# Attention stage: where the five remainder products of an image sit in PSUM, and the waits of the tensor engine that go with it

A Trainium2 kernel in raw Bass, reviewed for correctness before it was run.

## The reference

~~~python
import numpy as np
import jax
import jax.numpy as jnp
def _softmax(x, axis=-1):
    return jax.nn.softmax(x, axis=axis)
def _gelu(x):
    return jax.nn.gelu(x, approximate=True)
def _silu(x):
    return jax.nn.silu(x)
def _sigmoid(x):
    return jax.nn.sigmoid(x)
def _layernorm(x, axis=-1, eps=1e-05):
    m = jnp.mean(x, axis=axis, keepdims=True)
    v = jnp.var(x, axis=axis, keepdims=True)
    return (x - m) / jnp.sqrt(v + eps)
def _scatter_add(tgt, idx, src, axis=0):
    return tgt.at[idx].add(src)
def _segment_sum(src, seg, n):
    return jax.ops.segment_sum(src, seg, n)
kernel_name = 'mk_early_fusion_embed_d1_tok_img768_r4_2223f8'
def setup_inputs(seed: int=0):
    np.random.seed(seed)
    _w = jnp.asarray
    def _rec_inputs():
        import jax
        import jax.numpy as jnp
        _rk = jax.random.key(seed)
        x = -0.000222058 + 0.999998 * jax.random.normal(jax.random.fold_in(_rk, 1), (32, 3, 84, 84), jnp.float32)
        x_txt = jax.random.randint(jax.random.fold_in(_rk, 51), (32, 128), 0, 12563, jnp.int32)
        return (x, x_txt)
    x, x_txt = _rec_inputs()
    def _L0_tok_setup():
        import jax, jax.numpy as jnp
        import numpy as np
        from jax import lax
        HIDDEN = 192
        C_IN = 3
        PATCH = 16
        SIDE = 32
        NUM_PATCHES = SIDE * SIDE
        def _position_ids(nb_h, nb_w):
            boundaries = np.arange(1.0 / SIDE, 1.0, 1.0 / SIDE, dtype=np.float32)
            frac_h = np.arange(0.0, 1.0 - 1e-06, 1.0 / nb_h, dtype=np.float32)
            frac_w = np.arange(0.0, 1.0 - 1e-06, 1.0 / nb_w, dtype=np.float32)
            bh = np.searchsorted(boundaries, frac_h, side='right')
            bw = np.searchsorted(boundaries, frac_w, side='right')
            return jnp.asarray((bh[:, None] * SIDE + bw).reshape(-1), dtype=jnp.int32)
        key = jax.random.key(seed)
        k1, k2, k3 = jax.random.split(key, 3)
        pixel_values = jax.random.normal(k1, (32, C_IN, 128, 128), dtype=jnp.float32)
        conv_w = jax.random.normal(k2, (HIDDEN, C_IN, PATCH, PATCH), dtype=jnp.float32) * 0.02
        conv_b = jnp.zeros((HIDDEN,), dtype=jnp.float32)
        pos_table = jax.random.normal(k3, (NUM_PATCHES, HIDDEN), dtype=jnp.float32) * 0.02
        return {'pixel_values': pixel_values, 'conv_w': conv_w, 'conv_b': conv_b, 'pos_table': pos_table}
    _L0_tok_all = _L0_tok_setup()
    _L0_tok_in = {k: v for k, v in _L0_tok_all.items() if k in ('conv_w', 'conv_b', 'pos_table')}
    del _L0_tok_all
    def _L0_txt_setup():
        import jax, jax.numpy as jnp
        import numpy as np
        VOCAB, N_TURNS, OUT_DIM, POLY_DEG, MAX_POS = (50257, 8, 192, 4, 512)
        B, S = (16, 512)
        LN_EPS = 1e-12
        key = jax.random.key(seed)
        k1, k2, k3, k4 = jax.random.split(key, 4)
        turns = jax.random.randint(k1, (VOCAB, N_TURNS), -10, 11).astype(jnp.float32)
        poly_coeffs = jax.random.normal(k2, (N_TURNS, POLY_DEG + 1, OUT_DIM), dtype=jnp.float32) * 0.02
        pos_table = jax.random.normal(k3, (MAX_POS, OUT_DIM), dtype=jnp.float32) * 0.02
        ln_gamma = jnp.ones((OUT_DIM,), dtype=jnp.float32)
        ln_beta = jnp.zeros((OUT_DIM,), dtype=jnp.float32)
        input_ids = jax.random.randint(k4, (B, S), 0, VOCAB)
        return {'turns': turns, 'poly_coeffs': poly_coeffs, 'pos_table': pos_table, 'ln_gamma': ln_gamma, 'ln_beta': ln_beta, 'input_ids': input_ids}
    _L0_txt_all = _L0_txt_setup()
    _L0_txt_in = {k: v for k, v in _L0_txt_all.items() if k in ('turns', 'poly_coeffs', 'pos_table', 'ln_gamma', 'ln_beta')}
    del _L0_txt_all
    def _L0_attn_setup():
        import jax, jax.numpy as jnp
        import numpy as np
        ALPHA = 0.35
        BITS_A = 8
        BITS_W = 8
        BITS_S = 4
        NUM_HEADS = 12
        def round_ln(x):
            y = jnp.floor(jnp.log2(x))
            up = x - 2.0 ** y > 2.0 ** (y + 1.0) - x
            return y + up.astype(x.dtype)
        def fq_act(x, bits=BITS_A):
            xmin = x.min()
            xmax = x.max()
            scale = jnp.maximum((xmax - xmin) / (2.0 ** bits - 1.0), 1e-08)
            zp = jnp.round(-xmin / scale)
            q = jnp.clip(jnp.round(x / scale) + zp, 0.0, 2.0 ** bits - 1.0)
            return ((q - zp) * scale, scale)
        def fq_weight(w, bits=BITS_W):
            wmax = jnp.maximum(jnp.abs(w).max(axis=1, keepdims=True), 1e-08)
            scale = wmax / (2.0 ** (bits - 1) - 1.0)
            q = jnp.clip(jnp.round(w / scale), -2.0 ** (bits - 1), 2.0 ** (bits - 1) - 1.0)
            return q * scale
        def _int_polynomial(x_int, sf):
            c0, c1, c2 = (0.35815147, 0.96963238, 1.0)
            b_int = jnp.floor(c1 / c0 / sf)
            c_int = jnp.floor(c2 / c0 / (sf * sf))
            z = x_int * (x_int + b_int) + c_int
            return (z, c0 * sf * sf)
        def _int_exp(x_int, sf):
            ln2 = -0.6931
            n = 30.0
            x0_int = jnp.floor(ln2 / sf)
            x_int = jnp.maximum(x_int, n * x0_int)
            qf = jnp.floor(x_int / x0_int)
            r = x_int - x0_int * qf
            exp_int, exp_sf = _int_polynomial(r, sf)
            exp_int = jnp.maximum(jnp.floor(exp_int * 2.0 ** (n - qf)), 0.0)
            return (exp_int, exp_sf / 2.0 ** n)
        def log_int_softmax(x, sf, bits=BITS_S):
            x_int = x / sf
            x_int = x_int - x_int.max(axis=-1, keepdims=True)
            exp_int, _ = _int_exp(x_int, sf)
            exp_sum = exp_int.sum(axis=-1, keepdims=True)
            BIG = 2.0 ** 31
            ratio = jnp.where(exp_int > 0.0, exp_sum / jnp.maximum(exp_int, 1.0), BIG)
            softmax_out = jnp.round(ratio)
            rounds = round_ln(jnp.maximum(softmax_out, 1.0))
            mask = rounds >= 2.0 ** bits
            qlog = jnp.clip(rounds, 0.0, 2.0 ** bits - 1.0)
            return jnp.where(mask, 0.0, 2.0 ** (-qlog))
        key = jax.random.key(seed)
        ks = jax.random.split(key, 5)
        B, N, C = (64, 197, 192)
        return {'x': jax.random.normal(ks[0], (B, N, C), jnp.float32), 'qkv_w': jax.random.normal(ks[1], (3 * C, C), jnp.float32) * 0.02, 'qkv_b': jax.random.normal(ks[2], (3 * C,), jnp.float32) * 0.02, 'proj_w': jax.random.normal(ks[3], (C, C), jnp.float32) * 0.02, 'proj_b': jax.random.normal(ks[4], (C,), jnp.float32) * 0.02}
    _L0_attn_all = _L0_attn_setup()
    _L0_attn_in = {k: v for k, v in _L0_attn_all.items() if k in ('qkv_w', 'qkv_b', 'proj_w', 'proj_b')}
    del _L0_attn_all
    def _L0_ffn_setup():
        import jax, jax.numpy as jnp
        import numpy as np
        B, T, H, F, E = (128, 32, 192, 768, 3)
        key = jax.random.key(seed)
        ks = jax.random.split(key, 4)
        s = 0.02
        return {'x': jax.random.normal(ks[0], (B, T, H), jnp.float32), 'Wg': jax.random.normal(ks[1], (E, H), jnp.float32) * s, 'W1': jax.random.normal(ks[2], (E, H, F), jnp.float32) * s, 'b1': jnp.zeros((E, F), jnp.float32), 'W2': jax.random.normal(ks[3], (E, F, H), jnp.float32) * s, 'b2': jnp.zeros((E, H), jnp.float32)}
    _L0_ffn_all = _L0_ffn_setup()
    _L0_ffn_in = {k: v for k, v in _L0_ffn_all.items() if k in ('Wg', 'W1', 'b1', 'W2', 'b2')}
    del _L0_ffn_all
    return {'x': x, 'x_txt': x_txt, 'L0_tok_conv_w': _L0_tok_in['conv_w'], 'L0_tok_conv_b': _L0_tok_in['conv_b'], 'L0_tok_pos_table': _L0_tok_in['pos_table'], 'L0_txt_turns': _L0_txt_in['turns'], 'L0_txt_poly_coeffs': _L0_txt_in['poly_coeffs'], 'L0_txt_pos_table': _L0_txt_in['pos_table'], 'L0_txt_ln_gamma': _L0_txt_in['ln_gamma'], 'L0_txt_ln_beta': _L0_txt_in['ln_beta'], 'L0_attn_qkv_w': _L0_attn_in['qkv_w'], 'L0_attn_qkv_b': _L0_attn_in['qkv_b'], 'L0_attn_proj_w': _L0_attn_in['proj_w'], 'L0_attn_proj_b': _L0_attn_in['proj_b'], 'L0_ffn_Wg': _L0_ffn_in['Wg'], 'L0_ffn_W1': _L0_ffn_in['W1'], 'L0_ffn_b1': _L0_ffn_in['b1'], 'L0_ffn_W2': _L0_ffn_in['W2'], 'L0_ffn_b2': _L0_ffn_in['b2']}
def reference(x, x_txt, L0_tok_conv_w, L0_tok_conv_b, L0_tok_pos_table, L0_txt_turns, L0_txt_poly_coeffs, L0_txt_pos_table, L0_txt_ln_gamma, L0_txt_ln_beta, L0_attn_qkv_w, L0_attn_qkv_b, L0_attn_proj_w, L0_attn_proj_b, L0_ffn_Wg, L0_ffn_W1, L0_ffn_b1, L0_ffn_W2, L0_ffn_b2):
    import jax
    import jax.numpy as jnp
    def _L0_tok_ref(pixel_values, conv_w, conv_b, pos_table):
        import jax, jax.numpy as jnp
        import numpy as np
        from jax import lax
        HIDDEN = 192
        C_IN = 3
        PATCH = 16
        SIDE = 32
        NUM_PATCHES = SIDE * SIDE
        def _position_ids(nb_h, nb_w):
            boundaries = np.arange(1.0 / SIDE, 1.0, 1.0 / SIDE, dtype=np.float32)
            frac_h = np.arange(0.0, 1.0 - 1e-06, 1.0 / nb_h, dtype=np.float32)
            frac_w = np.arange(0.0, 1.0 - 1e-06, 1.0 / nb_w, dtype=np.float32)
            bh = np.searchsorted(boundaries, frac_h, side='right')
            bw = np.searchsorted(boundaries, frac_w, side='right')
            return jnp.asarray((bh[:, None] * SIDE + bw).reshape(-1), dtype=jnp.int32)
        B, _, H, W = pixel_values.shape
        nb_h, nb_w = (H // PATCH, W // PATCH)
        patches = lax.conv_general_dilated(pixel_values, conv_w, window_strides=(PATCH, PATCH), padding='VALID', dimension_numbers=('NCHW', 'OIHW', 'NCHW'))
        patches = patches + conv_b[None, :, None, None]
        embeddings = patches.reshape(B, HIDDEN, nb_h * nb_w).transpose(0, 2, 1)
        pos_ids = _position_ids(nb_h, nb_w)
        pos_emb = pos_table[pos_ids]
        return embeddings + pos_emb[None, :, :]
    def _L0_txt_ref(turns, poly_coeffs, pos_table, ln_gamma, ln_beta, input_ids):
        import jax, jax.numpy as jnp
        import numpy as np
        VOCAB, N_TURNS, OUT_DIM, POLY_DEG, MAX_POS = (50257, 8, 192, 4, 512)
        B, S = (16, 512)
        LN_EPS = 1e-12
        b, s = input_ids.shape
        x = turns[input_ids]
        powers = x[..., None] ** jnp.arange(POLY_DEG + 1, dtype=x.dtype)
        emb = jnp.einsum('bstp,tpd->bsd', powers, poly_coeffs)
        emb = emb + pos_table[:s][None, :, :]
        mu = jnp.mean(emb, axis=-1, keepdims=True)
        var = jnp.mean(jnp.square(emb - mu), axis=-1, keepdims=True)
        out = (emb - mu) * jax.lax.rsqrt(var + LN_EPS) * ln_gamma + ln_beta
        return out
    def _L0_attn_ref(x, qkv_w, qkv_b, proj_w, proj_b):
        import jax, jax.numpy as jnp
        import numpy as np
        ALPHA = 0.35
        BITS_A = 8
        BITS_W = 8
        BITS_S = 4
        NUM_HEADS = 12
        def round_ln(x):
            y = jnp.floor(jnp.log2(x))
            up = x - 2.0 ** y > 2.0 ** (y + 1.0) - x
            return y + up.astype(x.dtype)
        def fq_act(x, bits=BITS_A):
            xmin = x.min()
            xmax = x.max()
            scale = jnp.maximum((xmax - xmin) / (2.0 ** bits - 1.0), 1e-08)
            zp = jnp.round(-xmin / scale)
            q = jnp.clip(jnp.round(x / scale) + zp, 0.0, 2.0 ** bits - 1.0)
            return ((q - zp) * scale, scale)
        def fq_weight(w, bits=BITS_W):
            wmax = jnp.maximum(jnp.abs(w).max(axis=1, keepdims=True), 1e-08)
            scale = wmax / (2.0 ** (bits - 1) - 1.0)
            q = jnp.clip(jnp.round(w / scale), -2.0 ** (bits - 1), 2.0 ** (bits - 1) - 1.0)
            return q * scale
        def _int_polynomial(x_int, sf):
            c0, c1, c2 = (0.35815147, 0.96963238, 1.0)
            b_int = jnp.floor(c1 / c0 / sf)
            c_int = jnp.floor(c2 / c0 / (sf * sf))
            z = x_int * (x_int + b_int) + c_int
            return (z, c0 * sf * sf)
        def _int_exp(x_int, sf):
            ln2 = -0.6931
            n = 30.0
            x0_int = jnp.floor(ln2 / sf)
            x_int = jnp.maximum(x_int, n * x0_int)
            qf = jnp.floor(x_int / x0_int)
            r = x_int - x0_int * qf
            exp_int, exp_sf = _int_polynomial(r, sf)
            exp_int = jnp.maximum(jnp.floor(exp_int * 2.0 ** (n - qf)), 0.0)
            return (exp_int, exp_sf / 2.0 ** n)
        def log_int_softmax(x, sf, bits=BITS_S):
            x_int = x / sf
            x_int = x_int - x_int.max(axis=-1, keepdims=True)
            exp_int, _ = _int_exp(x_int, sf)
            exp_sum = exp_int.sum(axis=-1, keepdims=True)
            BIG = 2.0 ** 31
            ratio = jnp.where(exp_int > 0.0, exp_sum / jnp.maximum(exp_int, 1.0), BIG)
            softmax_out = jnp.round(ratio)
            rounds = round_ln(jnp.maximum(softmax_out, 1.0))
            mask = rounds >= 2.0 ** bits
            qlog = jnp.clip(rounds, 0.0, 2.0 ** bits - 1.0)
            return jnp.where(mask, 0.0, 2.0 ** (-qlog))
        B, N, C = x.shape
        H = NUM_HEADS
        hd = C // H
        attn_scale = hd ** (-0.5)
        gmax = jnp.maximum(jnp.abs(x).max(axis=(0, 1)), 1e-08)
        wmax = jnp.maximum(jnp.abs(qkv_w).max(axis=0), 1e-08)
        cs = gmax ** ALPHA / wmax ** (1.0 - ALPHA)
        cs = 2.0 ** round_ln(cs)
        x_s = x / cs[None, None, :]
        w_s = qkv_w * cs[None, :]
        xq, _ = fq_act(x_s)
        wq = fq_weight(w_s)
        h = jnp.einsum('bnc,mc->bnm', xq, wq) + qkv_b
        h, _ = fq_act(h)
        qkv = h.reshape(B, N, 3, H, hd).transpose(2, 0, 3, 1, 4)
        q, k, v = (qkv[0], qkv[1], qkv[2])
        attn = jnp.einsum('bhnd,bhmd->bhnm', q, k) * attn_scale
        attn, a_scale = fq_act(attn)
        attn = log_int_softmax(attn, a_scale)
        out = jnp.einsum('bhnm,bhmd->bhnd', attn, v)
        out = out.transpose(0, 2, 1, 3).reshape(B, N, C)
        out, _ = fq_act(out)
        pw = fq_weight(proj_w)
        out = jnp.einsum('bnc,mc->bnm', out, pw) + proj_b
        out, _ = fq_act(out)
        return out
    def _L0_ffn_ref(x, Wg, W1, b1, W2, b2):
        import jax, jax.numpy as jnp
        import numpy as np
        B, T, H, F, E = (128, 32, 192, 768, 3)
        scores = jax.nn.softmax(jnp.mean(x, axis=1) @ Wg.T, axis=-1)
        _, idx = jax.lax.top_k(scores, 1)
        sel = idx[:, 0]
        h = jax.nn.gelu(jnp.einsum('bth,ehf->betf', x, W1) + b1[None, :, None, :], approximate=False)
        y = jnp.einsum('betf,efh->beth', h, W2) + b2[None, :, None, :]
        w = scores * jax.nn.one_hot(sel, E, dtype=scores.dtype)
        out = jnp.einsum('beth,be->bth', y, w)
        return out
    h = _L0_tok_ref(x, L0_tok_conv_w, L0_tok_conv_b, L0_tok_pos_table)
    h = jnp.concatenate([h, _L0_txt_ref(L0_txt_turns, L0_txt_poly_coeffs, L0_txt_pos_table, L0_txt_ln_gamma, L0_txt_ln_beta, x_txt)], axis=1)
    h = h + _L0_attn_ref(_layernorm(h, axis=-1), L0_attn_qkv_w, L0_attn_qkv_b, L0_attn_proj_w, L0_attn_proj_b)
    h = h + _L0_ffn_ref(_layernorm(h, axis=-1), L0_ffn_Wg, L0_ffn_W1, L0_ffn_b1, L0_ffn_W2, L0_ffn_b2)
    return h
_drawn_inputs = setup_inputs
def setup_inputs(seed=0):
    import zlib
    import numpy as np
    out = dict(_drawn_inputs(seed))
    spreads = {'L0_tok_conv_b': (0.0, 0.1),
     'L0_txt_ln_gamma': (1.0, 0.2),
     'L0_txt_ln_beta': (0.0, 0.1),
     'L0_ffn_b1': (0.0, 0.666),
     'L0_ffn_b2': (0.0, 0.1)}
    factors = {'L0_tok_pos_table': 6.754,
     'L0_txt_pos_table': 200.0,
     'L0_attn_qkv_b': 8.0,
     'L0_attn_proj_b': 2.85,
     'L0_ffn_Wg': 200.0}
    for name, (base, spread) in spreads.items():
        noise = np.random.default_rng([zlib.crc32(name.encode()), seed]).standard_normal(out[name].shape)
        drawn = base * np.exp(spread * noise) if base else spread * noise
        out[name] = jnp.asarray(drawn.astype(out[name].dtype))
    for name, factor in factors.items():
        out[name] = (out[name] * factor).astype(out[name].dtype)
    return out
~~~

## The kernel before

This version passed the check below.

Parts that the change does not touch are left out, as marked.

~~~python
from contextlib import ExitStack
import numpy as np
import concourse.bass as bass
from concourse import mybir
ALU = mybir.AluOpType
ACT = mybir.ActivationFunctionType
F32 = mybir.dt.float32
BF16 = mybir.dt.bfloat16
F16 = mybir.dt.float16
I16 = mybir.dt.int16
U8, U16 = mybir.dt.uint8, mybir.dt.uint16
I32 = mybir.dt.int32
AX = mybir.AxisListType.X
RMAX = bass.bass_isa.ReduceOp.max
P = 128
B, NI, NT = 32, 25, 128
N = NI + NT
T = B * N
IW = N - 32
ID = 32 - NI
C = 192
CK = (128, 64)
G = B // 4
NTILE = B + G
H, HD = 12, 16
HT = H // 4
RT = H + HT
E, FF = 3, 768
KI = 6
FT = FF // P
BIG = 3.0e38
LEVELS = 255.0
ROUND = 12582912.0
EXPONENT = -8388608
LN2 = float(np.log(2.0))
V_UNIT = 2.0 ** 40
P_UNIT = 2.0 ** 111 / V_UNIT
PARTS = 3
WORD = 1024
NUDGE = 2.0 ** -13
SHARE = float(np.float32(4.0 / 9.0 * (1.0 + 2.0 ** -23)))
LOWER = 2.0 ** -64
RANKS = 255.5 * 128 + 0.5 - 128.0 * (254 - 64)
LAST, FIRST = 241.0 * 128, 16.0 * 128
def ds(start, size):
    return bass.ds(start, size)
class Ctx:
# ... lines 48 to 51 left out
    def sb(self, name, shape, dt=F32, stack=None):
        return (stack or self.stack).enter_context(self.nc.sbuf_tensor(name, shape, dt))
    def ps(self, name, shape, dt=F32, stack=None):
        return (stack or self.stack).enter_context(self.nc.psum_tensor(name, shape, dt))
    def sem(self, name):
        return self.stack.enter_context(self.nc.semaphore(name))
def embed(k, m):
    nc, d = k.nc, k.d
    Hres, xnT, ident = m["H"], m["xnT"], m["ident"]
    PIECES = 4
    HALVES = 3
    EARLY = 3
    with ExitStack() as st:
# ... lines 65 to 94 left out
        with nc.Block() as block:
# ... lines 96 to 223 left out
            def _(v):
# ... lines 225 to 256 left out
                def statistics2(g):
                    v.wait_ge(h_ok, 4 * g + 4)
                    v.wait_ge(img_out, g + 1)
                    for w in range(5):
                        v.bn_stats(stat2[:, w, :], Hres[:, 4 * g + w if w < 4 else B + g, :]).then_inc(stats2, 1)
                    for w in range(5):
                        v.wait_ge(stats2, 5 * g + w + 1)
# ... lines 264 to 274 left out
                def ends(piece, kt, groups):
                    cols = xnT[:, kt, groups[0] * 4 * N:(groups[-1] + 1) * 4 * N]
                    v.wait_ge(xt_out, groups[-1] + (1 if kt == 0 else 5))
                    v.tensor_reduce(ep[:, 0, kt, piece:piece + 1], cols, AX, ALU.max)
                    v.tensor_reduce(ep[:, 1, kt, piece:piece + 1], cols, AX, ALU.min, negate=True)
# ... lines 280 to 324 left out
def quant_inputs(k, m):
# ... lines 326 to 328 left out
    with ExitStack() as st:
# ... lines 330 to 344 left out
        with nc.Block() as block:
# ... lines 346 to 352 left out
            def _(act):
                act.wait_ge(gmax_ok, 1)
                act.activation(lng[:, :], cs[:, :], ACT.Ln).then_inc(lns, 1)
                act.wait_ge(x_ok, 1)
                act.activation(xp[:, :], packed, ACT.Identity, scale=inv[:, 1:2]).then_inc(lns, 1)
                for kt in range(2):
                    act.wait_ge(wps, kt + 1)
# ... lines 360 to 383 left out
            def _(v):
# ... lines 385 to 420 left out
                for half, rows in enumerate((low, high)):
                    v.tensor_scalar(xqT[low, 1, half * T // 2:(half + 1) * T // 2], xp[rows, :], cap[low, :], None, ALU.min)
def heads16(w, kt, first, count):
    return w[:, kt, first * 32:(first + count) * 32].rearrange("p (h f) -> p h f", f=32)[:, :, 0:HD]
def image_cols(x):
    return x.rearrange("p (b n) -> p b n", n=N)[:, :, IW:N]
def range_h(k, m):
    nc = k.nc
    xqT, wqT, wdT = m["xqT"], m["wqT"], m["wdT"]
    TILES, NCH, W, SLOTS, LAG = 5, 6, T // 12, 4, 2
    UNITS = NCH * TILES
# ... lines 432 to 511 left out
def quant_qkv(k, m):
    nc, d = k.nc, k.d
    xqT, xqI, wqT, qk, vt, vi = (m[x] for x in ("xqT", "xqI", "wqT", "qk", "vt", "vi"))
    NCH, W = B // 2, 2 * N
    with ExitStack() as st:
# ... lines 517 to 530 left out
        with nc.Block() as block:
# ... lines 532 to 567 left out
            def _(act):
                with act.Fori(0, NCH) as i:
                    for u in range(2):
                        act.wait_ge(q_prod, i * 2 + u + 1)
                        act.wait_ge(q_done, i * 2 + u + 1)
                        for t in range(3):
                            j = 3 * u + t
                            ins = act.activation(qi[:, u, t, :], pq[:, u, t, 0:W], ACT.Identity, scale=m["ap"][:, j:j + 1], bias=m["biasp"][:, j:j + 1])
                        ins.then_inc(q_int, 1)
            @block.vector
            def _(v):
# ... lines 579 to 604 left out
                def v_shift(z, n):
                    v.wait_ge(v_scaled, n + 3)
                    v.tensor_tensor(v16[:, z, :, :], vf[:, z, :, :], both(1), ALU.add).then_inc(v_int, 1)
                def v_limit(z, n, out, scale, pairs):
                    v.wait_ge(v_int, n + 1)
                    whole = v16[:, z, :, :].rearrange("p w (r q f) -> p (w r) q f", q=2, f=HD) if pairs else v16[:, z, :, :].rearrange("p w (h f) -> p (w h) f", f=HD)
                    v.tensor_scalar(out, whole, cap, scale, ALU.min, ALU.mult).then_inc(v_done, 1)
                def body(i, z):
                    q_limit(i, 0)
# ... lines 614 to 623 left out
class Stage:
# ... lines 625 to 629 left out
    def free(self, eng, n, u):
        if not (isinstance(n, int) and n < 2):
            eng.wait_ge(self.scored, (n - 1) * (RT // 3))
    def load(self, sp, n, u):
# ... lines 634 to 638 left out
    def ready(self, pe, n, half, u):
        pe.wait_ge(self.loaded[u], (half + 1) * 128)
    def scores_at(self, pe, n, u, i, bank, top=None, pick=None):
        qk = self.m["qk"]
        if top is not None:
            pe.matmul(bank[:, 0:3 * N], top, pick[:, 3 * i:3 * i + 3, :].rearrange("p w n -> p (w n)"), start=True, stop=False, skip_group_check=True)
        for w in range(3):
            t, j = divmod(3 * i + w, 4)
            lhs, rhs = (qk[:, n, t, 0:NT], self.kb[:, u, t, j, :]) if t < HT else \
                (self.qb[:, u, w, :, :].rearrange("p j n -> p (j n)"), qk[:, n, HT + w, :])
            mm = pe.matmul(bank[:, w * N:(w + 1) * N], lhs, rhs, start=(top is None), stop=True, skip_group_check=(top is not None))
        mm.then_inc(self.scored, 1)
def range_scores(k, m):
    W, RING, SLOTS = N // 2 + 1, 4, 4
    with ExitStack() as st:
# ... lines 654 to 666 left out
        CLEARED = 4
# ... lines 668 to 675 left out
        def early(n, count):
            return isinstance(n, int) and n < count
        slot = lambda u, b: (3 * u + b) % SLOTS
        columns = lambda bank: bank[:, 0:5 * W]
        with k.nc.Block() as block:
            @block.gpsimd
# ... lines 682 to 714 left out
            def _(act):
                def negate(n, u):
                    if not early(n, RING):
                        act.wait_ge(summed, (n - RING) * 3 + 3)
                    act.activation(nq[:, u, :, :], qk[:, n, 0:HT, 0:NT], ACT.Copy, scale=-1.0).then_inc(negated, 1)
                def body(n, u):
                    if not (isinstance(n, int) and n + 1 == B):
                        negate(n + 1, (u + 1) % RING)
                    for b in range(3):
# ... lines 724 to 740 left out
            def _(pe):
                pe.wait_ge(cleared, CLEARED)
                for s in range(SLOTS):
                    pe.matmul(columns(banks[:, s, 0, :]), zero[:, 0:P], zero[:, :], start=True, stop=True)
                first, second = slice(0, W), slice(N - W, N)
                def operands(n, u, t):
                    return ((qk[:, n, t, 0:NT], nq[:, u, t, :], lambda c: kb[:, u, t, :, c]),
                            (qb[:, u, t, :, :].rearrange("p j n -> p (j n)"), nqb[:, u, t, :, :].rearrange("p j n -> p (j n)"), lambda c: qk[:, n, HT + t, c]))
                def parts(bank):
                    return bank[:, 0:4 * W].rearrange("p (j n) -> p j n", n=W), bank[:, 4 * W:5 * W]
                def differences(n, u, b):
                    if b == 0:
# ... lines 753 to 755 left out
                        pe.wait_ge(turned, n + 1)
                    if not (isinstance(n, int) and 3 * n + b < SLOTS):
                        pe.wait_ge(seen, n * 3 + b + 1 - SLOTS)
                    for i, (out, (q, minus, keys)) in enumerate(zip(parts(banks[:, slot(u, b), 1, :]), operands(n, u, b))):
                        pe.matmul(out, q, keys(first), start=(i == 0), stop=False, skip_group_check=True)
                        mm = pe.matmul(out, minus, keys(second), start=False, stop=True, skip_group_check=True)
                    mm.then_inc(parted, 1)
                def extremes(n, u, b):
                    pe.wait_ge(split, n * 3 + b + 1)
                    low, high = (parts(banks[:, slot(u, b), i, :]) for i in range(2))
                    for lo, hi, (q, minus, keys) in zip(low, high, operands(n, u, b)):
                        pe.matmul(lo, minus, keys(first), start=False, stop=True, skip_group_check=True)
                        mm = pe.matmul(hi, q, keys(second), start=False, stop=True, skip_group_check=True)
                    mm.then_inc(summed, 1)
# ... lines 770 to 827 left out
def attention(k, m):
    NB = RT // 3
    HALF = 8
    CHUNK = 8
    GROUPS = 3
    ROOM = (-1, 0, -2, 1, 2)
    with ExitStack() as st:
        sb = lambda n, s, t=F32: k.sb(n, s, t, st)
        s = m["at_stage"]
        vt, vbd, con, identb = (m[x] for x in ("vt", "vbd", "con", "identb"))
        pick, tops, line = m["pick"], m["tops"], m["line"]
        c = lambda i: con[:, i:i + 1]
        word, pw, oct_ = (sb(x, [P, RT, N], I16) for x in ("word", "pow2", "octave"))
        dist = word[:, :, :].bitcast(U8).rearrange("p t (n two) -> p t n two", two=2)[:, :, :, 0]
        identh, steph = sb("ident_half", [P, P], F16), sb("octave_step", [P, P], F16)
        ex, top = sb("expo", [P, RT, N]), sb("weight_top", [P, RT, N])
        tot, inv = sb("total", [P, RT]), sb("inv_total", [P, RT])
        topT, row_top = sb("top_rows", [P, B // 2, P], BF16), sb("row_top", [P, 2, P], BF16)
        old = m["vi"].rearrange("p g c -> p (g c)")
        vs = old[:, 0:6 * P].rearrange("p (u c) -> p u c", u=2)
        vbs, zero = sb("v_image_row", [P, 2, HT * 4 * HD], BF16), sb("zero_column", [P, 2], BF16)
        pi, pk = sb("p_image", [P, H, 32], BF16), sb("p_both", [P, HT, 32], BF16)
        pall = sb("pT_all", [P, H * N + HT * (P + 32)], BF16)
        ptT = pall[:, 0:H * N].rearrange("p (h n) -> p h n", n=N)
        piT = pall[:, H * N:H * N + HT * P].rearrange("p (t n) -> p t n", n=P)
        pjT = pall[:, H * N + HT * P:H * N + HT * (P + 32)].rearrange("p (t n) -> p t n", n=32)
        high = top[:, :, :].bitcast(BF16).rearrange("p w (n two) -> p w n two", two=2)[:, :, :, 1]
        banks, rem = k.ps("at_banks", [P, 3, 512], F32, st), k.ps("at_rem", [P, 2, 512], F32, st)
        pT, po = k.ps("at_pT", [P, 2, 1024], BF16, st), k.ps("at_out", [P, 512], F32, st)
        sem = lambda *names: (k.sem("at_" + y) for y in names)
        set_up, top_first, topT_ps, topT_sb = sem("set_up", "top_first", "topT_ps", "topT_sb")
        words_set, evicted, oct_done, pw_done, rem_done, sq_done = sem("words_set", "evicted", "oct_done", "pw_done", "rem_done", "sq_done")
        e_done, tot_done, inv_done, w_done, y_done, i_done = sem("e_done", "tot_done", "inv_done", "w_done", "y_done", "i_done")
        pi_done, pj_index, pk_done, pj_done, tr_done, ev_done, pv_done, out_done = sem(
            "pi_done", "pj_index", "pk_done", "pj_done", "tr_done", "ev_done", "pv_done", "out_done")
        pj_loaded, a_done = k.sem("pj_loaded"), k.sem("at_a_done")
        vs_in, top_in = ([k.sem(f"at_{x}{u}") for u in range(2)] for x in ("vs_in", "top_in"))
        halves = (slice(0, HALF), slice(HALF, RT))
        flat = lambda a, r: a[:, r, :].rearrange("p w n -> p (w n)")
        bank = lambda a, b: a[:, 3 * b:3 * b + 3, :].rearrange("p w n -> p (w n)")
        def steps(eng, body):
            for kk in range(4):
                body(kk // 2, kk % 2)
            with eng.Fori(2, B // 2 - 1) as i:
                for kk in range(2):
                    body(i, kk)
            for kk in range(4):
                body(B // 2 - 1 + kk // 2, kk % 2)
        def batch(i, kk, lag):
            if isinstance(i, int) and not 0 <= i * 2 + kk - lag < B:
                return None
            return i * 2 + kk - lag, (kk - lag) % 2, i + (kk - lag) // 2
        def first(n, count):
            return isinstance(n, int) and n < count
        def chunks_at(i, kk):
            if not isinstance(i, int) or i > 0:
                return ()
            return ((1,), (2, 3))[kk]
        def rows_of(chunk):
            low = 64 * (chunk // 2)
            return topT[low:low + PARTS * RT, chunk % 2 * CHUNK:(chunk % 2 + 1) * CHUNK, :].rearrange("p n q -> p (n q)")
        with k.nc.Block() as block:
            @block.gpsimd
            def _(pool):
                pool.memset(word[:, :, :], WORD).then_inc(words_set, 1)
            @block.sync
            def _(sp):
                def values(n, u):
                    if not first(n, 2):
                        sp.wait_ge(pv_done, n - 1)
                    sp.dma_start(vs[:, u, :], vt[:, n, :]).then_inc(vs_in[u], 16)
                    sp.dma_start(vbs[:, u, :], vbd[:, n, :, :, :].rearrange("p t j f -> p (t j f)")).then_inc(vs_in[u], 16)
                def row(n, u, upper):
                    s.load(sp, n, u)
                    low = 64 * upper
                    sp.dma_start(row_top[0:PARTS * RT, u, :], topT[low:low + PARTS * RT, n - upper * (B // 2), :]).then_inc(top_in[u], 16)
                    values(n - 2, u)
                for t, x in ((m["pj_raw"], "wproj"), (m["pj_brow"], "projb")):
                    sp.dma_start(t[:, :, :] if x == "wproj" else t[:, :], k.d[x]).then_inc(pj_loaded, 16)
                sp.wait_ge(topT_sb, 1)
                for u in range(2):
                    row(2 + u, u, 0)
                for u in range(2):
                    row(4 + u, u, 0)
                sp.wait_ge(topT_sb, B // CHUNK)
                with sp.Fori(3, B // 4) as i:
                    for u in range(2):
                        row(i * 2 + u, u, 0)
                with sp.Fori(B // 4, B // 2) as i:
                    for u in range(2):
                        row(i * 2 + u, u, 1)
                for u in range(2):
                    values(B - 2 + u, u)
            @block.tensor
            def _(pe):
                def turn_tops(chunk):
                    if chunk >= 2:
                        pe.wait_ge(topT_sb, chunk - 1)
                    for j in range(CHUNK):
                        mm = pe.transpose(pT[0:PARTS * RT, chunk % 2, j * P:(j + 1) * P],
                                          tops[:, chunk * CHUNK + j, :, :].rearrange("p i t -> p (i t)"), identb[:, :])
                    mm.then_inc(topT_ps, 1)
                def scores(n, u, half, which):
                    for b in which:
                        if b == 0:
                            s.ready(pe, n, half, u)
                            if first(n, 2):
                                pe.wait_ge(top_first, 1)
                            else:
                                pe.wait_ge(top_in[u], half * 16)
                        if not (first(n, 1) and b < 3):
                            pe.wait_ge(evicted, n * NB + ROOM[b])
                        s.scores_at(pe, n, u, b, banks[:, b % 3, :], row_top[:, u, :], pick)
                def remainder(n, u, which):
                    pe.wait_ge(evicted, n * NB + NB)
                    pe.wait_ge(oct_done, n + 1)
                    for b in which:
                        if not (first(n, 1) and b < 2):
                            pe.wait_ge(sq_done, n * NB + b - 1)
                        out = rem[:, (u + b) % 2, 0:3 * N]
                        pe.matmul(out, identh[:, :], bank(word, b).bitcast(F16), start=True, stop=False)
                        pe.matmul(out, steph[:, :], bank(oct_, b).bitcast(F16), start=False, stop=True).then_inc(rem_done, 1)
                def turn(n, u, which):
                    for g in which:
                        pe.wait_ge(i_done, n * 2 + min(g, 1) + 1)
                        if g == GROUPS - 1:
                            pe.wait_ge(pi_done, n + 1)
                        slot = (u + g) % 2
                        if first(n, 1) and g < 2:
                            pe.wait_ge(topT_sb, 3 + slot)
                        else:
                            pe.wait_ge(ev_done, n * GROUPS + g - 1)
                        for j in range(6):
                            t = 6 * g + j
                            src = high[:, t, 0:NT] if t < RT else pi[:, 4 * (t - RT):4 * (t - RT) + 4, :].rearrange("p j n -> p (j n)")
                            mm = pe.transpose(pT[:, slot, j * P:(j + 1) * P], src, identb[:, :])
                        mm.then_inc(tr_done, 1)
                def weighted(n, u, half):
                    pe.wait_ge(pj_done, n + 1)
                    pe.wait_ge(vs_in[u], half * 32 + 32)
                    if u == 0:
                        if not first(n, 1):
                            pe.wait_ge(out_done, half)
                        pe.matmul(po[:, 0:1], identb[:, :], zero[:, 0:1], start=True, stop=False, skip_group_check=True)
                    block = lambda b: (32 * ((6 * u + b) % 4), (6 * u + b) // 4 * N)
                    for t in range(HT):
                        lhs = vbs[:, u, t * 4 * HD:(t + 1) * 4 * HD]
                        p, q = block(2 * t)
                        pe.matmul(po[p:p + 64, q:q + NT], lhs, piT[:, t, :], start=False, stop=False, skip_group_check=True)
                        pe.matmul(po[p:p + 64, q + NT:q + N], lhs, pjT[:, t, ID:32], start=False, stop=False, skip_group_check=True)
                    for h in (0, 2, 4, 6, 1, 3, 5, 7, 8, 10, 9, 11):
                        p, q = block(h // 2)
                        mm = pe.matmul(po[p:p + 32, q:q + N], vs[:, u, h * 32:h * 32 + 32], ptT[:, h, :],
                                       start=False, stop=(h == H - 1), skip_group_check=True)
                    mm.then_inc(pv_done, 1)
                def body(i, kk):
                    now, last, nxt = batch(i, kk, 0), batch(i, kk, 2), batch(i, kk, -1)
                    if now is not None:
                        n, u, half = now
                        scores(n, u, half, range(3, NB))
                    for chunk in chunks_at(i, kk):
                        turn_tops(chunk)
                    if last is not None:
                        turn(last[0], last[1], (0, 1))
                    if nxt is not None:
                        scores(*nxt, (0,))
                    if last is not None:
                        turn(last[0], last[1], (2,))
                    if nxt is not None:
                        scores(*nxt, (1, 2))
                    if now is not None:
                        remainder(n, u, range(NB))
                    if last is not None:
                        weighted(*last)
# ... lines 1002 to 1006 left out
            def _(act):
                def keep_tops(chunk):
                    act.wait_ge(topT_ps, chunk + 1)
                    if chunk == 0:
                        act.activation(row_top[0:PARTS * RT, :, :].rearrange("p u q -> p (u q)"), pT[0:PARTS * RT, 0, 0:2 * P], ACT.Copy).then_inc(top_first, 1)
                    act.activation(rows_of(chunk), pT[0:PARTS * RT, chunk % 2, :], ACT.Copy).then_inc(topT_sb, 1)
                rank = lambda out, x: act.activation(out, x.bitcast(I16), ACT.Copy, bias=RANKS)
                def distances(n):
                    if not first(n, 1):
                        act.wait_ge(rem_done, n * NB)
                    for b in range(NB):
                        act.wait_ge(s.scored, n * NB + b + 1)
                        act.activation(dist[:, 3 * b:3 * b + 3, :], banks[:, b % 3, 0:3 * N].rearrange("p (t n) -> p t n", n=N), ACT.Copy, scale=per_step).then_inc(evicted, 1)
                def corner(n):
                    if not first(n, 1):
                        act.wait_ge(tr_done, n * GROUPS)
                        act.wait_ge(pk_done, n)
                    act.wait_ge(i_done, n * 2 + 2)
                    act.activation(pi[:, :, :].bitcast(I16), high[:, 0:H, IW:N].bitcast(I16), ACT.Copy).then_inc(pi_done, 1)
                    rank(pk[:, :, :], high[:, H:RT, IW:N]).then_inc(pj_index, 1)
                def ranks(n, u):
                    if not first(n, 1):
                        act.wait_ge(pv_done, n)
                    for g in range(GROUPS):
                        slot = pT[:, (u + g) % 2, :]
                        act.wait_ge(tr_done, n * GROUPS + g + 1)
                        if g < 2:
                            rank(ptT[:, 6 * g:6 * g + 6, 0:NT], slot[:, 0:6 * P].rearrange("p (h n) -> p h n", n=P)).then_inc(ev_done, 1)
                        else:
                            rank(ptT[:, :, NT:N], slot[:, 0:3 * P].rearrange("p (h n) -> p h n", n=32)[:, :, ID:32])
                            rank(piT[:, :, :], slot[:, 3 * P:6 * P].rearrange("p (t n) -> p t n", n=P)).then_inc(ev_done, 1)
                def both_shares(n):
                    act.wait_ge(inv_done, n + 1)
                    if not first(n, 1):
                        act.wait_ge(pj_index, n)
                    for t in range(H, RT):
                        ins = act.activation(top[:, t, :], ex[:, t, :], ACT.Copy, scale=inv[:, t:t + 1])
                    ins.then_inc(a_done, 1)
                def line_of(n, h):
                    act.wait_ge(w_done, n * 2 + h + 1)
                    if h == 1:
                        act.wait_ge(a_done, n + 1)
                    act.activation(flat(line, halves[h]), flat(top, halves[h]), ACT.Copy, scale=LOWER / 3.0, bias=1.5 * LOWER).then_inc(y_done, 1)
                def squares(n, u, which):
                    if not first(n, 1):
                        act.wait_ge(w_done, n * 2 - (1 if which[0] == 0 else 0))
                    for b in which:
                        act.wait_ge(rem_done, n * NB + b + 1)
                        act.activation(bank(ex, b), rem[:, (u + b) % 2, 0:3 * N], ACT.Square, scale=2.0 ** 24, bias=c(5)).then_inc(sq_done, 1)
                def collect(n, pair):
                    act.wait_ge(pv_done, n + 1)
                    act.activation(out_f32(m)[:, pair, :], po[:, 0:HT * N], ACT.Copy, scale=P_UNIT).then_inc(out_done, 1)
                def body(i, kk):
                    now, mid, last, gone = (batch(i, kk, lag) for lag in range(4))
                    if now is not None:
                        distances(now[0])
                    if gone is not None and gone[1] == 1:
                        collect(gone[0], gone[2])
                    for chunk in chunks_at(i, kk):
                        keep_tops(chunk)
                    if last is not None:
                        corner(last[0])
                        ranks(last[0], last[1])
                    if mid is not None:
                        both_shares(mid[0])
                    for h, which in enumerate(((0, 1), (2, 3, 4))):
                        if mid is not None:
                            line_of(mid[0], h)
                        if now is not None:
                            squares(now[0], now[1], which)
                act.wait_ge(words_set, 1)
                act.wait_ge(set_up, 4)
                per_step = act.alloc_register("per_step")
                act.load(per_step, con[0:1, 0:1].bitcast(I32))
                keep_tops(0)
                steps(act, body)
                collect(B - 1, B // 2 - 1)
            @block.vector
            def _(v):
                link, inv_step = chained(k, v), m["qa"][:, 1:2]
                v.tensor_scalar(c(5), inv_step, 0.96963238 / 0.35815147, 0.5, ALU.mult, ALU.subtract)
                v.tensor_scalar(steph[:, :], identb[:, :], c(1), -0.5, ALU.mult, ALU.mult).then_inc(set_up, 1)
                link(v.tensor_tensor(c(6), inv_step, inv_step, ALU.mult))
                v.tensor_scalar(c(5), c(5), ROUND, ROUND, ALU.add, ALU.subtract)
                v.tensor_copy(identh[:, :], identb[:, :]).then_inc(set_up, 1)
# ... lines 1092 to 1103 left out
                def body(i, kk):
# ... lines 1105 to 1107 left out
                    if yb is not None:
                        nb = yb[0]
                        v.wait_ge(pw_done, nb + 1)
                        for t in range(RT):
                            if t % 3 == 0:
                                v.wait_ge(sq_done, nb * NB + t // 3 + 1)
                            ins = v.scalar_tensor_tensor(ex[:, t, :], ex[:, t, :], c(7), pw[:, t, :].bitcast(BF16),
                                                         ALU.add, ALU.mult, accum_out=tot[:, t:t + 1])
                        ins.then_inc(e_done, 1)
# ... lines 1117 to 1119 left out
                    if yf is not None:
                        v.wait_ge(evicted, nf * NB + NB)
                        if not first(nf, 1):
                            v.wait_ge(rem_done, nf * NB)
                        v.tensor_scalar(oct_[:, :, :], word[:, :, :], c(3), c(4), ALU.mult, ALU.add).then_inc(oct_done, 1)
                    if yb is not None:
# ... lines 1126 to 1130 left out
                    if yb is not None:
                        v.wait_ge(inv_done, nb + 1)
                        if not first(nb, 1):
                            v.wait_ge(pj_index, nb)
                        for h, half in enumerate(halves):
                            if not first(nb, 1):
                                v.wait_ge(tr_done, nb * GROUPS - 1 + h)
                            heads = slice(half.start, min(half.stop, H))
                            share = inv[:, heads].unsqueeze(2).to_broadcast([P, heads.stop - heads.start, N])
                            v.tensor_tensor(top[:, heads, :], ex[:, heads, :], share, ALU.mult).then_inc(w_done, 1)
                    if yj is not None:
                        nj = yj[0]
                        v.wait_ge(pj_index, nj + 1)
                        if not first(nj, 1):
                            v.wait_ge(pv_done, nj)
                        v.transpose(pjT.rearrange("p t n -> p (t n)"), pk[:, :, :].rearrange("p t n -> p (t n)")).then_inc(pk_done, 1)
                        v.wait_ge(ev_done, nj * GROUPS + GROUPS)
                        v.wait_ge(pk_done, nj + 1)
                        v.tensor_scalar(pall[:, :].bitcast(U16), pall[:, :], LAST, FIRST, ALU.subtract, ALU.min).then_inc(pj_done, 1)
# ... lines 1150 to 1168 left out
def out_f32(m):
    return m["qkflat"].bitcast(F32)[:, 0:B // 2 * HT * N].rearrange("p (b n) -> p b n", n=HT * N)
def project(k, m):
    ident, identb, qh, qo, qp, wb, diag, brow, ones, top_out, w1h, w1l, w2h, w2l = (
        m[x] for x in ("ident", "identb", "qh", "qo", "qp", "pj_wb", "pj_diag", "pj_brow", "pj_ones", "pj_top", "w1h", "w1l", "w2h", "w2l"))
    PAIRS, CHUNKS, SLOTS = B // 2, 4, 4
    UNITS = PAIRS + G // 2
    WT = 4
    with ExitStack() as st:
        sb = lambda n, s, t=F32: k.sb(n, s, t, st)
        wT = sb("pj_wT", [P, WT, 2 * P], BF16)
        bias, part, onesb = sb("pj_bias", [P, C]), sb("pj_part", [P, PARTS, C], BF16), sb("pj_onesb", [P, P], BF16)
        brows = sb("pj_brows", [P, 2, C], BF16)
        row = sb("pj_row", [P, C])
# ... lines 1183 to 1188 left out
        Y = m["Y"]
# ... lines 1190 to 1193 left out
        real = out_f32(m)
        chunk = lambda a, c: a[:, c * PAIRS // CHUNKS:(c + 1) * PAIRS // CHUNKS, :, :].rearrange("p b t n -> p (b t n)")
        with k.nc.Block() as block:
            @block.sync
# ... lines 1198 to 1217 left out
            def _(pe):
# ... lines 1219 to 1231 left out
                def row_product(out, b, tokens, last):
                    p, odd = b // 2, b % 2
                    pe.matmul(out, oT[:, p, 2 * odd, tokens], wT[:, 3 * odd, 0:C], start=False, stop=False, skip_group_check=True)
                    return pe.matmul(out, oT[:, p, 1, tokens], wT[:, 1 + odd, 0:C], start=False, stop=last, skip_group_check=True)
                for unit in range(PAIRS):
                    if unit % (PAIRS // CHUNKS) == 0:
# ... lines 1238 to 1254 left out
            def _(act):
# ... lines 1256 to 1259 left out
                for c in range(CHUNKS):
                    act.wait_ge(o_int, c + 1)
                    act.activation(chunk(oT, c), chunk(o16, c), ACT.Copy).then_inc(oq, 1)
                act.wait_ge(w_in, 32)
                act.activation(w2h[:, :, :, :], w2[:, :, :, :], ACT.Copy).then_inc(w_hi, 1)
            @block.vector
            def _(v):
# ... lines 1267 to 1275 left out
                v.wait_ge(rps, 1)
                link(v.reciprocal(bias[:, :], pr[:, 0:C]))
                link(v.tensor_tensor(bias[:, :], bias[:, :], brow[:, :], ALU.mult))
                v.wait_ge(redd, 1)
                quant_params(v, link, mm[1], qo)
                link(v.tensor_tensor(inv[:, :], qo[:, 1:2], qh[:, 0:1], ALU.mult))
                def integers(c):
                    n = PAIRS // CHUNKS * HT * N
                    v.tensor_scalar(chunk(o16, c), flat[:, c * n:(c + 1) * n], inv[:, 0:1], qo[:, 3:4], ALU.mult, ALU.min).then_inc(o_int, 1)
                integers(0)
                link(v.tensor_scalar(bias[:, :], bias[:, :], qo[:, 1:2], None, ALU.mult))
                for i in range(PARTS):
                    link(v.tensor_copy(part[:, i, :], bias[:, :]))
                    if i < PARTS - 1:
                        link(v.tensor_tensor(bias[:, :], bias[:, :], part[:, i, :], ALU.subtract))
                for i in range(PARTS):
                    r = slice(32 * i, 32 * i + 1)
# ... lines 1293 to 1315 left out
def ffn_inputs(k, m):
# ... lines 1317 to 1319 left out
    with ExitStack() as st:
        sb = lambda n, s, t=F32: k.sb(n, s, t, st)
        flat = lambda x: m[x].rearrange("p b t j f -> p (b t j f)") if x == "vbd" else m[x].rearrange("p a b -> p (a b)")
        five = lambda x: x.rearrange("p (u w c) -> p u w c", u=2, w=5)
        y16, xn = five(flat("vbd")[:, E * FT * C:E * FT * C + 10 * C].bitcast(I16)), five(flat("line")[:, 0:10 * C])
# ... lines 1325 to 1334 left out
        def tokens(part, kt, g):
            r, plane = places[part][kt]
            return X[r, plane, g * 4 * N:(g + 1) * 4 * N].rearrange("p (v n) -> p v n", n=N)
        def turned(g, kt):
            u = g % 2
            return (ptx[0:CK[kt], u, kt, :].rearrange("p (v n) -> p v n", n=P),
                    pim[0:CK[kt], u, kt * P:(kt + 1) * P].rearrange("p (v n) -> p v n", n=32)[:, :, ID:32])
        with k.nc.Block() as block:
# ... lines 1343 to 1437 left out
            def _(v):
# ... lines 1439 to 1452 left out
                def statistics(g):
                    for w in range(5):
                        if w % 4 == 0:
                            v.wait_ge(h_ok, 2 * g + w // 4 + 1)
                        v.bn_stats(stat[:, w, :], Hres[:, 4 * g + w if w < 4 else B + g, :]).then_inc(stats, 1)
                    for w in range(5):
                        v.wait_ge(stats, 5 * (G + g) + w + 1)
# ... lines 1460 to 1502 left out
def experts(k, m):
    out, Hres = k.d["out"], m["H"]
    X, w1h, w1l, w2h, w2l, sel, gw, gwi, b2, b1s = (m[x] for x in ("X", "w1h", "w1l", "w2h", "w2l", "sel", "gw", "gwi", "b2", "b1s"))
    RING = SLOTS = 4
    HI, BOTH, LO = slice(0, NT), slice(IW, IW + 64), slice(N + 32, N + 32 + NT)
    with ExitStack() as st:
# ... lines 1509 to 1533 left out
        with k.nc.Block() as block:
# ... lines 1535 to 1597 left out
            def _(act):
                act.sem_inc(h_act, 2 * FT)
                with act.Fori(0, B // 2) as i:
                    for u in range(2):
                        n = i * 2 + u
                        act.wait_ge(g_room, n + 1)
                        for f in range(FT):
                            if f % 3 == 0:
                                wait_apart(act, h_acc, n * 2 + f // 3 + 1, k.passed)
                            act.activation(g[:, u, f, :], p1[:, u, f // 3, (f % 3) * N:(f % 3 + 1) * N], ACT.Gelu,
                                           bias=b1s[:, f, ds(n, 1)]).then_inc(h_act, 1)
            @block.vector
            def _(v):
# ... lines 1611 to 1719 left out
def layout(i):
# ... lines 1721 to 1730 left out
    r["posimg"] = np.tile(pos, (4, 1))
    rows = lambda a: np.broadcast_to(a, (P, a.shape[-1]))
    r["convb"], r["gamma"], r["beta"] = rows(f["L0_tok_conv_b"]), rows(f["L0_txt_ln_gamma"]), rows(f["L0_txt_ln_beta"])
    r["postxt"] = np.tile(f["L0_txt_pos_table"][:NT], (1, 2))
# ... lines 1735 to 1770 left out
def kernel(**inputs):
# ... lines 1772 to 1775 left out
    d = {n: nc.dram_tensor("in_" + n, a.shape, mybir.dt.from_np(a.dtype), kind="ExternalInput").ap() for n, a in arrays.items()}
    d["out"] = nc.dram_tensor("out_0", (B, N, C), F32, kind="ExternalOutput").ap()
# ... lines 1778 to 1782 left out
~~~

## The change

Each image has five remainder products, which used to alternate between the two `rem` banks, so the tensor engine had to wait for a square before the third. The change sends product 2 to the transpose bank `pT[:, u, :]`, viewed as fp32, and leaves products 0, 3 and 1, 4 on `rem[0]` and `rem[1]`. The first three products of an image can then be issued without waiting for any of that image's squares. New waits on `sq_done`, `ev_done` and `topT_sb` hand the transpose bank back and forth between its users.

~~~diff
--- before.py
+++ after.py
@@ -864,8 +864,12 @@
         vs_in, top_in = ([k.sem(f"at_{x}{u}") for u in range(2)] for x in ("vs_in", "top_in"))
         halves = (slice(0, HALF), slice(HALF, RT))
         flat = lambda a, r: a[:, r, :].rearrange("p w n -> p (w n)")
         bank = lambda a, b: a[:, 3 * b:3 * b + 3, :].rearrange("p w n -> p (w n)")
+        def rem_at(u, b):
+            if b == 2:
+                return pT[:, u, :].bitcast(F32)[:, 0:3 * N]
+            return rem[:, b % 3, 0:3 * N]
         def steps(eng, body):
             for kk in range(4):
                 body(kk // 2, kk % 2)
             with eng.Fori(2, B // 2 - 1) as i:
@@ -922,8 +926,10 @@
             def _(pe):
                 def turn_tops(chunk):
                     if chunk >= 2:
                         pe.wait_ge(topT_sb, chunk - 1)
+                    if chunk == 2:
+                        pe.wait_ge(sq_done, 3)
                     for j in range(CHUNK):
                         mm = pe.transpose(pT[0:PARTS * RT, chunk % 2, j * P:(j + 1) * P],
                                           tops[:, chunk * CHUNK + j, :, :].rearrange("p i t -> p (i t)"), identb[:, :])
                     mm.then_inc(topT_ps, 1)
@@ -941,11 +947,17 @@
                 def remainder(n, u, which):
                     pe.wait_ge(evicted, n * NB + NB)
                     pe.wait_ge(oct_done, n + 1)
                     for b in which:
-                        if not (first(n, 1) and b < 2):
+                        if b > 2:
+                            pe.wait_ge(sq_done, n * NB + b - 2)
+                        elif b == 2 and first(n, 2):
+                            pe.wait_ge(topT_sb, 1 if u == 0 else CHUNK // 2)
+                        elif b == 2:
+                            pe.wait_ge(ev_done, n * GROUPS - GROUPS)
+                        elif b < 2 and not first(n, 1):
                             pe.wait_ge(sq_done, n * NB + b - 1)
-                        out = rem[:, (u + b) % 2, 0:3 * N]
+                        out = rem_at(u, b)
                         pe.matmul(out, identh[:, :], bank(word, b).bitcast(F16), start=True, stop=False)
                         pe.matmul(out, steph[:, :], bank(oct_, b).bitcast(F16), start=False, stop=True).then_inc(rem_done, 1)
                 def turn(n, u, which):
                     for g in which:
@@ -956,8 +968,10 @@
                         if first(n, 1) and g < 2:
                             pe.wait_ge(topT_sb, 3 + slot)
                         else:
                             pe.wait_ge(ev_done, n * GROUPS + g - 1)
+                        if g == 1 and not (isinstance(n, int) and n == B - 1):
+                            pe.wait_ge(sq_done, n * NB + NB + 3)
                         for j in range(6):
                             t = 6 * g + j
                             src = high[:, t, 0:NT] if t < RT else pi[:, 4 * (t - RT):4 * (t - RT) + 4, :].rearrange("p j n -> p (j n)")
                             mm = pe.transpose(pT[:, slot, j * P:(j + 1) * P], src, identb[:, :])
@@ -1051,9 +1065,9 @@
                     if not first(n, 1):
                         act.wait_ge(w_done, n * 2 - (1 if which[0] == 0 else 0))
                     for b in which:
                         act.wait_ge(rem_done, n * NB + b + 1)
-                        act.activation(bank(ex, b), rem[:, (u + b) % 2, 0:3 * N], ACT.Square, scale=2.0 ** 24, bias=c(5)).then_inc(sq_done, 1)
+                        act.activation(bank(ex, b), rem_at(u, b), ACT.Square, scale=2.0 ** 24, bias=c(5)).then_inc(sq_done, 1)
                 def collect(n, pair):
                     act.wait_ge(pv_done, n + 1)
                     act.activation(out_f32(m)[:, pair, :], po[:, 0:HT * N], ACT.Copy, scale=P_UNIT).then_inc(out_done, 1)
                 def body(i, kk):
~~~

## The check

The check is the build for the chip, then a run in the instruction-level simulator with its race detector on. The run must end, and the outputs must be finite and agree with the reference within bounds. The ways it can end:

A. it passes
B. a data race: two accesses to the same memory (SBUF, PSUM or DRAM) that nothing orders, a PSUM bank conflict among them
C. a semaphore race: a wait that different increments can meet, or an increment or clear that is not ordered with a wait and can change what the wait sees
D. deadlock or hang: instructions wait on each other for ever, whether the build finds the cycle, the simulator stops, or the run times out
E. NaN or inf turns up in an output or on the way
F. wrong values: finite, but they differ from the reference by more than the check allows
G. a read of memory that was never written or still holds another tile's data, or an access out of bounds
H. the build refuses the kernel: no space, an operand or instruction that the hardware rules do not allow, or a check of the builder such as low-precision accumulation
I. the chip stops the program with an error

## The review, before the run

`NB` is 5, `GROUPS` is 3, `N` is 153, `B` is 32. At step s the tensor engine runs scores(s, 3..4), turn(s-2), scores(s+1, 0..2), remainder(s), weighted(s-2). ScalarE runs distances(s), corner and ranks(s-2), both_shares(s-1), then line_of(s-1) interleaved with squares(s).

**The shared `pT` banks, the riskiest place.** Product 2 of image s goes to bank s%2.
- Steady state, before the write: the last user of that bank is turn(s-2, g=2), in slot (u+2)%2 = s%2. ScalarE reads it in ranks, whose last increment brings `ev_done` to 3(s-2)+3 = 3s-3. That equals `n * GROUPS - GROUPS`.
- Steady state, after the write: turn(s-1, 0) takes the other bank, and turn(s-1, 1) takes s%2. Its wait `n * NB + NB + 3` with n = s-1 is 5s+3, the square of (s, b=2).
- turn(n, 0) keeps its old wait, `ev_done` 3n-1. That covers turn(n-1, 1), which already waited for the earlier square in the same bank.

**Start.**
- remainder(0, 2) uses bank 0 after `topT_sb` 1, so keep_tops(0) has finished. The first copy of the pair increments `top_first`, and `topT_sb` 1 covers it too through ScalarE order, as the old chunk 2 wait did.
- turn_tops(2) returns to bank 0 after `sq_done` 3, which is square (0, 2).
- remainder(1, 2) uses bank 1 after `CHUNK // 2` = 4, so keep_tops(3) has finished.
- turn(0, 0) waits for `topT_sb` 3. turn(0, 1) waits for `topT_sb` 4 and `sq_done` 8, which is square (1, 2).

**End.** turn(30, 1) waits for 158 = 31·5+3, and the total is 160. turn(31, 1) would ask for 163, and `n == B - 1` skips it. n is a Python int in the unrolled tail, so the test works. In the loop n runs over 4..29, so the general branch is right.

**The `rem` banks.**
- b=0 waits for 5n-1, square (n-1, 3), the last user of `rem[0]`.
- b=1 waits for 5n, square (n-1, 4), the last user of `rem[1]`.
- b=3 waits for 5n+1 and b=4 for 5n+2, the squares of b=0 and b=1 of the same image.
- For n=0 the first two need no wait, and the other two still wait for 1 and 2.
- `b % 3` never reaches 2, because that case returns earlier.

**Cycles.**
- turn(s-2, 1) now needs square (s-1, 2). That is ScalarE's next work after line_of(s-2, 1), which `i_done` appears to require already. Its other inputs are `w_done` 2(s-1) and remainder(s-1, 2), issued in the previous tensor step.
- remainder(s, 2) needs ranks(s-2), which rests on turn(s-2) and weighted(s-3), both issued earlier. The old wait on square (s, 0) lay later in ScalarE's order, so this wait is weaker.
- turn_tops(2) needs step 0's squares, which rest on remainder(0) and keep_tops(1). No path returns to step 1.

**Weaker knowledge after remainder.** The tensor engine has now seen 5n+2 squares, where it used to see 5n+3. weighted still has explicit waits on `pj_done`, `vs_in` and `out_done`. The reuse of `word`, `octave` and `ex` is ordered by `rem_done` and `w_done`, which are unchanged.

**Shape and dtype.** `pT[:, u, :]` is 1024 bf16, one 2 KiB bank, so the fp32 view has 512 columns and 459 are used. Writer and reader both call `rem_at(u, b)` with the same parity.

**Written bits.** The two matmuls are adjacent, with `start=True` on the first. The Trainium skill's PSUM page says this clears the bank's bits in the quadrants written, so the second adds to the first alone. Later 2-byte transposes overwrite and never accumulate.

**Numerics.** Operands, order within each product and the square are unchanged.

**Least trust.** The widening bitcast of a sliced PSUM access pattern as a matmul output is the least proven form. Same-width PSUM bitcasts and a bf16-to-fp32 SBUF bitcast already exist, and offset and length divide evenly. The hidden VectorE lines come next, though nothing suggests that they touch `rem` or `pT`.

Chances: A 90%, B 3%, C 1%, D 2%, E 0.5%, F 1%, G 0.5%, H 1.5%, I 0.5%.
Forecast: A.

## The result

The version passed the check.

## An earlier try

An earlier version of this change deadlocked:

~~~text
DeadlockException: Deadlock detected!
simulate(): machine quiescent with 21 timeline(s) still parked — deadlock:
  core 0 I-4940: parked on DeviceAcquire { device: Engine { engine: PE, component: WAIT_STAGE }, role: OTHER, parts: DeviceParts { mask: 65535, mode: 0 } }
  core 0 I-4940: parked on SemWait { wait: SyncWait { sync_type: semaphore, id: 189, ant_name: Some("at_sq_done"), wait_mode: sem_ge_imm, wait_value: Some(163), wait_reg: None }, receive_overhead_ns: 29 }
  core 0 I-4941: parked on DeviceAcquire { device: Engine { engine: PE, component: WAIT_STAGE }, role: OTHER, parts: DeviceParts { mask: 65535, mode: 0 } }
  core 0 I-4942: parked on DeviceAcquire { device: Engine { engine: PE, component: WAIT_STAGE }, role: OTHER, parts: DeviceParts { mask: 65535, mode: 0 } }
  core 0 I-4943: parked on DeviceAcquire { device: Engine { engine: PE, component: WAIT_STAGE }, role: OTHER, parts: DeviceParts { mask: 65535, mode: 0 } }
  core 0 I-4944: parked on DeviceAcquire { device: Engine { engine: PE, component: WAIT_STAGE }, role: OTHER, parts: DeviceParts { mask: 65535, mode: 0 } }
[cut]
~~~

From that version to this one:

~~~diff
--- before.py
+++ after.py
@@ -963,19 +963,19 @@
                     for g in which:
                         pe.wait_ge(i_done, n * 2 + min(g, 1) + 1)
                         if g == GROUPS - 1:
                             pe.wait_ge(pi_done, n + 1)
                         slot = (u + g) % 2
                         if first(n, 1) and g < 2:
                             pe.wait_ge(topT_sb, 3 + slot)
                         else:
                             pe.wait_ge(ev_done, n * GROUPS + g - 1)
-                        if g == 1:
+                        if g == 1 and not (isinstance(n, int) and n == B - 1):
                             pe.wait_ge(sq_done, n * NB + NB + 3)
                         for j in range(6):
                             t = 6 * g + j
                             src = high[:, t, 0:NT] if t < RT else pi[:, 4 * (t - RT):4 * (t - RT) + 4, :].rearrange("p j n -> p (j n)")
                             mm = pe.transpose(pT[:, slot, j * P:(j + 1) * P], src, identb[:, :])
                         mm.then_inc(tr_done, 1)
                 def weighted(n, u, half):
                     pe.wait_ge(pj_done, n + 1)
                     pe.wait_ge(vs_in[u], half * 32 + 32)
~~~

## Which parts matter

Each of these was run through the same check:

- the change without its part at lines 926 to 926 (from `for j in range(CHUNK):`) of the kernel before: passed the check
- the change without its part at lines 945 to 947 (from `if not (first(n, 1) and b < 2):`) of the kernel before: read memory that it had not written, or went out of bounds ("RuntimeError: Attempt to read data for psum tensor at_pT (id: 14) accessed memory that's potentially conflicting with /   - ptext (line 55, ")
- the change without its part at lines 1055 to 1055 (from `act.activation(bank(ex, b), rem[:, (u + b) % 2, 0:3 * N], ACT.Square, `) of the kernel before: failed with a data race ("PsumBankConflict: PSUM bank conflict (core 0): Activation READ(at_rem) and the earlier PE WRITE(at_rem) both use PSUM bank 3, partitions 0-31, and nothing orders them: the earlier instruction is PE instruction #1486 and engine Activation is only synchronized with PE instructions through #1484. Two engines may not access one 2048-byte PSUM bank within the same 32-partition quadrant at the same time, reads included and whether or not their bytes overlap (here partitions 0-127 on PE and 0-127 on Activation): the bank is one single-ported RAM per partition a")

## Why

The version holds because every handover of a transpose bank between product 2, the transposes and ScalarE has a count that is both late enough and reachable. Below, "step s" is the body whose current image is s.

**The count at the end decides most.** `turn` waits for `sq_done` at `n * NB + NB + 3`. Squares give 5·32 = 160 increments in all. The last ones come in step 31, since `batch` returns None for `now` in steps 32 and 33.
- `turn(31, …)` runs on the tensor engine in step 33, after all of them. Without the guard it asks for 31·5+8 = 163.
- The earlier try parked on exactly that: `at_sq_done`, `wait_value: Some(163)`. This was no cycle: no instruction was left that could raise the count.
- `not (isinstance(n, int) and n == B - 1)` removes that wait only. It is safe, since no image 32 writes bank 0, and `ev_done` at 93 covers ranks(30), that bank's last reader.

**By the lines shown, the same wait at n = 30 must stay.** There it asks for 158, which is square (31, 2).
- For n up to 29, the `scores(n, u, half, range(3, NB))` at the head of the body waits for `evicted` at 5s+1. ScalarE gives that count after all squares of image s-1, so order exists already.
- In step 32 there are no scores. In the lines shown, only the 158 orders this reuse of bank 1. A guard that also skipped B-2 would leave a likely bank conflict. No run left this wait out.

**turn_tops(2) had cover already.** The run without `pe.wait_ge(sq_done, 3)` passed. In step 1, scores(1, 3) comes first and waits for `evicted` 6. ScalarE gives that after squares(0), which include the reader of bank 0. The new wait is harmless but not needed.

**Product 2 after the transposes.**
- `n * GROUPS - GROUPS` is 3n-3, the last increment of ranks(n-2), whose third group reads bank n%2. One less would admit the write while that read may be running (not run).
- Image 1 needs `CHUNK // 2` = 4, because ScalarE does distances(1) before keep_tops(2) and keep_tops(3). The `evicted` wait does not cover them.

**Writer and reader must change together.**
- Without the new `remainder` code, ScalarE reads product 2 from `pT` while the tensor engine writes it to `rem`. The run ended with a read of `at_pT` "potentially conflicting with" `ptext`. The early transposes fill only `PARTS * RT` = 45 partitions, which fits a read of older bytes elsewhere.
- Without the new square, ScalarE reads product 2 from the old alternating `rem` bank. The run ended in a `PsumBankConflict` on `at_rem`.
- With both in place, b=3 and b=4 wait for squares of b=0 and b=1: 5n+1 and 5n+2.

**The view and the sum.** The fp32 view has 512 columns, and 459 are used. Each product starts with `start=True`, so it does not add to what the transposes left. The build and the numeric check accepted both.

**Not settled.** The runs with a part left out do not isolate `ev_done`, `topT_sb`, or each `sq_done` wait. The first of those runs removes one wait; the second removes several together with the address. Some VectorE lines are left out, so what `i_done` implies is not shown.

## On a chip

No chip run is shown. The Trainium skill's PSUM page says that two engines on one bank and quadrant at the same time raise an error and can corrupt data, and that a matmul with the first flag clears the written-bits; the first is why the handovers need order, and the second supports sharing the bank. That page does not report this exact mix of fp32 products and bf16 transposes in one bank, so the values on a chip remain open.

## The review in hindsight

The forecast was right. The deciding step was to compare the largest wait with the total: "turn(31, 1) would ask for 163, and `n == B - 1` skips it." The earlier try deadlocked on that very number. Following bank s%2 through `ev_done` 3s-3 and `sq_done` 5s+3 closed the rest. One slip: 4..29 are the steps of the loop; in `turn` n runs over 2..27 there, and the general branch is still right.

One small gap: under "Start" it gives `sq_done` 3 as the order for turn_tops(2). The run without that wait passed. The `evicted` wait in scores(1, 3..4), placed ahead of turn_tops in the same body, already puts the reuse after squares(0). The same reading shows that the new `turn` wait adds order in the lines shown only at n = 30, a point the review did not single out.

Its place of least trust, the widening bitcast, gave no trouble.

## What to carry to other kernels

When a wait looks ahead to the next image's work, compute its value on the last trip and compare it with the total number of increments; a wait beyond the total hangs, as the earlier try did. Exempt only the trip that has no successor, check what else orders that trip's own access, and check that the trip before it keeps its order. When a buffer moves to another bank, change the writer, the reader and the waits together: the runs with one side left out failed with a foreign read and with a bank conflict. Before calling a wait essential, look for an earlier wait on the same engine whose increment follows the same work, since one such wait here could go without failing the check.
